# A change to a kernel

A Trainium2 kernel in Tile. Each change is traced through the code before it is run; then its result is given, and at the end why.

## The inputs

From the reference program:

~~~python
kernel_name = 'mk_prb_d1_jaxref_r4_c800f6'
_drawn_inputs = setup_inputs
def setup_inputs(seed: int=0):
    np.random.seed(seed)
    _w = jnp.asarray
    def _L0_attn_setup():
        import jax, jax.numpy as jnp
        import numpy as np
        B, S, D = (2, 512, 256)
        N_HEADS, N_KV_HEADS = (16, 4)
        HEAD_DIM = D // N_HEADS
        KV_GROUPS = N_HEADS // N_KV_HEADS
        ROPE_BASE = 10000.0
        def _apply_rope(t, cos, sin):
            t1, t2 = jnp.split(t, 2, axis=-1)
            return jnp.concatenate([t1 * cos - t2 * sin, t1 * sin + t2 * cos], axis=-1)
        key = jax.random.key(seed)
        ks = jax.random.split(key, 5)
        s = 0.02
        return {'x': jax.random.normal(ks[0], (B, S, D), dtype=jnp.float32), 'wq': jax.random.normal(ks[1], (D, D), dtype=jnp.float32) * s, 'wk': jax.random.normal(ks[2], (D, N_KV_HEADS * HEAD_DIM), dtype=jnp.float32) * s, 'wv': jax.random.normal(ks[3], (D, N_KV_HEADS * HEAD_DIM), dtype=jnp.float32) * s, 'wo': jax.random.normal(ks[4], (D, D), dtype=jnp.float32) * s}
    _L0_attn_in = _L0_attn_setup()
    def _L0_ffn_setup():
        import jax, jax.numpy as jnp
        import numpy as np
        B, N, D = (4, 512, 256)
        SPARSITY = 0.01
        key = jax.random.key(seed)
        k1, k2, k3 = jax.random.split(key, 3)
        x = jax.random.normal(k1, (B, N, D), dtype=jnp.float32)
        spatial = jax.random.normal(k2, (D, D), dtype=jnp.float32) * 0.02
        freq = jnp.fft.fft(spatial, axis=-1)
        k = int(D * SPARSITY)
        mag = jnp.abs(freq)
        kth = jax.lax.top_k(mag, k)[0][:, -1:]
        w_sparse = jnp.where(mag >= kth, freq, 0.0 + 0j)
        bias = jax.random.normal(k3, (D,), dtype=jnp.float32) * 0.01
        return {'x': x, 'w_freq_real': jnp.real(w_sparse).astype(jnp.float32), 'w_freq_imag': jnp.imag(w_sparse).astype(jnp.float32), 'bias': bias}
    _L0_ffn_in = _L0_ffn_setup()
    _d = {'L0_attn_x': _L0_attn_in['x'], 'L0_attn_wq': _L0_attn_in['wq'], 'L0_attn_wk': _L0_attn_in['wk'], 'L0_attn_wv': _L0_attn_in['wv'], 'L0_attn_wo': _L0_attn_in['wo'], 'L0_ffn_w_freq_real': _L0_ffn_in['w_freq_real'], 'L0_ffn_w_freq_imag': _L0_ffn_in['w_freq_imag'], 'L0_ffn_bias': _L0_ffn_in['bias']}
    _x0 = _d['L0_attn_x']
    _d['L0_attn_x'] = jax.random.normal(jax.random.fold_in(jax.random.key(seed), 1), (2, 2048, 256), dtype=_x0.dtype)
    del _x0
    return _d
def setup_inputs(seed=0):
    import zlib
    import numpy as np
    out = dict(_drawn_inputs(seed))
    spreads = {}
    factors = {'L0_attn_wq': 8.0,
     'L0_attn_wk': 8.0,
     'L0_attn_wv': 8.0,
     'L0_attn_wo': 8.0,
     'L0_ffn_bias': 27.383}
    for name, (base, spread) in spreads.items():
        noise = np.random.default_rng([zlib.crc32(name.encode()), seed]).standard_normal(out[name].shape)
        drawn = base * np.exp(spread * noise) if base else spread * noise
        out[name] = jnp.asarray(drawn.astype(out[name].dtype))
    for name, factor in factors.items():
        out[name] = (out[name] * factor).astype(out[name].dtype)
    return out
~~~

## The kernel

This version passes the check below. Lines that stand in the diff are not repeated here, as marked.

~~~python
from contextlib import ExitStack
import numpy as np
import concourse.bass as bass
import concourse.tile as tile
from concourse import mybir
from concourse.masks import make_identity
from concourse._compat import with_exitstack
F32 = mybir.dt.float32
BF16 = mybir.dt.bfloat16
AF = mybir.ActivationFunctionType
ALU = mybir.AluOpType
AX = mybir.AxisListType
PSUM = bass.MemoryType.PSUM
P = 128
EPS = 1e-5
NEG = -1e30
@with_exitstack
def tile_attn_plus_spectral_ffn(
    ctx: ExitStack,
    tc: tile.TileContext,
    x: bass.AP,
    wq: bass.AP,
    wk: bass.AP,
    wv: bass.AP,
    wo: bass.AP,
    w_re: bass.AP,
    w_im: bass.AP,
    bias: bass.AP,
    rope: bass.AP,
    dft: bass.AP,
# ... lines 31 to 37 stand in the diff
    NH = D // DH
    NG = NH // NKV
    KVD = NKV * DH
    QD = 32
# ... lines 42 to 83 stand in the diff
    nc.vector.tensor_copy(ident_h, ident)
    masks = []
    for name, sign in (("mask", 1), ("mask_t", -1)):
        m = const.tile([P, P], BF16, tag=name, name=name)
        nc.gpsimd.memset(m, 0.0)
        nc.gpsimd.affine_select(
            out=m, in_=m, pattern=[[-sign, P]], compare_op=ALU.is_ge, fill=NEG, base=0,
            channel_multiplier=sign,
        )
        masks.append(m)
# ... lines 94 to 147 stand in the diff
                        ps, w[:, c, cols], f[:, c, :],
# ... lines 149 to 364 stand in the diff
]
def _rope_table(s, half):
    freq = np.float32(1.0) / np.float32(10000.0) ** (
        np.arange(half, dtype=np.float32) / np.float32(half)
    )
    ang = (np.arange(s, dtype=np.float32)[:, None] * freq[None, :]).astype(np.float64)
    t = np.stack([np.cos(ang), np.sin(ang), -np.sin(ang)], axis=1).astype(np.float32)
    return np.ascontiguousarray(t.reshape(s // P, P, 3 * half).transpose(1, 0, 2)).reshape(P, -1)
def _dft_table(d):
    k = np.outer(np.arange(d), np.arange(d)) % d
    ang = 2.0 * np.pi * k / d
    return np.stack([np.cos(ang), np.sin(ang)]).astype(np.float32)
def kernel(**inputs):
    import concourse.bacc as _bacc
    from concourse.bass_utils import run_bass_kernel_spmd as _run
    nc = _bacc.Bacc("TRN2", target_bir_lowering=False, num_devices=1)
    arrays, args = {}, []
    def give(name, a):
        a = np.ascontiguousarray(a)
        arrays[name] = a
        args.append(nc.dram_tensor(name, a.shape, mybir.dt.from_np(a.dtype), kind="ExternalInput").ap())
    for name in _INS:
        give(f"in_{name}_dram", inputs[name])
    b, s, d = inputs["L0_attn_x"].shape
    give("rope_dram", _rope_table(s, 8))
    give("dft_dram", _dft_table(d))
    args.append(nc.dram_tensor("out_0_dram", (b, s, d), F32, kind="ExternalOutput").ap())
    with tile.TileContext(nc) as tc:
        tile_attn_plus_spectral_ffn(tc, *args)
    r = _run(nc, [arrays], core_ids=[0])
    return r.results[0]["out_0_dram"]
~~~

## The check

Each version is built for the chip and then run in the instruction-level simulator with its race detector on. The run must end, and the outputs must be finite and agree with the reference within bounds. A version can fail by a data race, a semaphore race, a deadlock, NaN or inf, wrong values, a read of memory that it has not written, or a refusal by the build. The simulator fills memory that was never written with NaN and refuses most reads of bytes that still belong to an earlier tile. Tile gives a tile its slot at its first write; tiles of one tag take their slots in the order in which the code first writes them, while other ready work may be reordered; a deadlock over slots is found when the kernel is built.

## Change 1, to the kernel above

~~~diff
--- before.py
+++ after.py
@@ -31,7 +31,8 @@
     out: bass.AP,
 ):
     nc = tc.nc
-    B, S, D = x.shape
+    _, S, D = x.shape
+    B = x.shape[0]
     DH = 16
     HALF = DH // 2
     NKV = wk.shape[1] // DH
@@ -42,42 +43,55 @@
     SB = 512
     NI = SB // P
     NJ = S // SB
-    NBLK = B * NJ
     NK = D // P
     SCALE = DH ** -0.5
-    NQK = NH + NKV
+    NC = NK + 1
+    HP = P // 2
+    QPART = "hhmhmlm"
+    KPART = "hmhlmhl"
+    KC = DH * len(QPART)
+    KA = KC + 3
+    blocks = [(b, j) for j in range(NJ) for b in range(B)]
+    NB = len(blocks)
+    at_block = {bj: n for n, bj in enumerate(blocks)}
     const = ctx.enter_context(tc.tile_pool(name="const", bufs=1))
-    work = ctx.enter_context(tc.tile_pool(name="work", bufs=3))
-    esp = ctx.enter_context(tc.tile_pool(name="es", bufs=6))
+    work = ctx.enter_context(tc.tile_pool(name="work", bufs=1))
+    ps_st = ctx.enter_context(tc.tile_pool(name="ps_st", bufs=3, space=PSUM))
     ps_s = ctx.enter_context(tc.tile_pool(name="ps_s", bufs=2, space=PSUM))
     ps_av = ctx.enter_context(tc.tile_pool(name="ps_av", bufs=1, space=PSUM))
-    ps_m = ctx.enter_context(tc.tile_pool(name="ps_m", bufs=3, space=PSUM))
-    def bank(name):
-        return ps_m.tile([P, 512], F32, tag="m", name=name)
-    xb = [const.tile([P, NI, D], F32, tag=f"x{n}", name=f"x{n}") for n in range(NBLK)]
-    for n in range(NBLK):
-        b, j = divmod(n, NJ)
-        nc.sync.dma_start(
-            out=xb[n], in_=x[b, j * SB : (j + 1) * SB, :].rearrange("(i p) d -> p i d", p=P)
-        )
-    wqkv = const.tile([P, NK, D + 2 * KVD], F32, name="wqkv")
-    at = 0
-    for w in (wq, wk, wv):
-        nc.scalar.dma_start(
-            out=wqkv[:, :, at : at + w.shape[1]], in_=w.rearrange("(c p) n -> p c n", p=P)
-        )
-        at += w.shape[1]
+    def pair_bank(name, dt=F32):
+        return ps_s.tile([P, 2, SB * 4 // mybir.dt.size(dt)], dt, tag="s", name=name)
+    order = ctx.enter_context(tc.manual_schedule())
+    def block_rows(n):
+        b, j = blocks[n]
+        return x[b, j * SB : (j + 1) * SB, :].rearrange("(i p) d -> p i d", p=P)
+    xt = {}
+    def load_x(n):
+        xt[n] = work.tile([P, NI, D], F32, tag="xt", bufs=2, name=f"xt{n}")
+        nc.sync.dma_start(out=xt[n], in_=block_rows(n))
+    load_x(0)
+    wq_sb = const.tile([P, NK, D], F32, name="wq_sb")
+    nc.scalar.dma_start(out=wq_sb, in_=wq.rearrange("(c p) n -> p c n", p=P))
+    wk_sb = const.tile([P, NK, KVD], F32, name="wk_sb")
+    nc.scalar.dma_start(out=wk_sb, in_=wk.rearrange("(c p) n -> p c n", p=P))
+    wv_sb = const.tile([P, NK, KVD], F32, name="wv_sb")
+    nc.scalar.dma_start(out=wv_sb, in_=wv.rearrange("(c p) n -> p c n", p=P))
     trig = const.tile([P, S // P, 3, HALF], F32, name="trig")
     nc.scalar.dma_start(out=trig, in_=rope.rearrange("p (t k d) -> p t k d", k=3, d=HALF))
+    xs = {}
+    load_x(1)
+    xs[1] = xt[1]
+    for n in range(2, NB):
+        xs[n] = work.tile([P, NI, D], F32, tag="es", bufs=6, name=f"xs{n}")
+        nc.sync.dma_start(out=xs[n], in_=block_rows(n))
     wo_sb = const.tile([P, NK, D], F32, name="wo_sb")
-    wre = const.tile([P, NK, D], F32, name="wre")
-    wim = const.tile([P, NK, D], F32, name="wim")
-    dc = const.tile([P, NK, D], F32, name="dc")
-    ds_ = const.tile([P, NK, D], F32, name="ds")
-    for t, src in ((wre, w_re), (wim, w_im), (dc, dft[0]), (ds_, dft[1]), (wo_sb, wo)):
-        nc.gpsimd.dma_start(out=t, in_=src.rearrange("(c p) n -> p c n", p=P))
     bias_sb = const.tile([P, D], F32, name="bias_sb")
     nc.gpsimd.dma_start(out=bias_sb, in_=bias.partition_broadcast(P))
+    nc.gpsimd.dma_start(out=wo_sb, in_=wo.rearrange("(c p) n -> p c n", p=P))
+    spec = {}
+    for name, src in (("wre", w_re), ("wim", w_im), ("dc", dft[0]), ("ds", dft[1])):
+        spec[name] = work.tile([P, NK, D], F32, tag="attT", bufs=4, name=name)
+        nc.gpsimd.dma_start(out=spec[name], in_=src.rearrange("(c p) n -> p c n", p=P))
     ident = const.tile([P, P], F32, name="ident")
     make_identity(nc, ident)
     ident_h = const.tile([P, P], BF16, name="ident_h")
@@ -94,54 +108,77 @@
     mask, mask_t = masks
     eps = const.tile([P, 1], F32, name="eps")
     nc.vector.memset(eps, EPS)
-    qkp = []
-    for i in range(NI):
-        t = const.tile([P, NQK, QD], F32, tag=f"qkp{i}", name=f"qkp{i}")
-        nc.vector.memset(t, 0.0)
-        nc.vector.memset(t[:, NH:NQK, DH : DH + 1], 1.0)
-        qkp.append(t)
-    mean = {}
-    rstd = {}
-    def row_stats(lo, hi):
-        m = (hi - lo) * NI
-        mv = const.tile([P, m, 2], F32, tag=f"mv{lo}", name=f"mv{lo}")
-        for n in range(lo, hi):
+    rstd, shift = {}, {}
+    def row_stats(blks, tiles):
+        m = len(blks) * NI
+        mv = const.tile([P, m, 2], F32, tag=f"mv{blks[0]}", name=f"mv{blks[0]}")
+        for k, n in enumerate(blks):
             for i in range(NI):
-                st = work.tile([P, 6], F32, tag="bn", name=f"bn{n}_{i}")
-                nc.vector.bn_stats(st, xb[n][:, i, :])
-                nc.vector.bn_aggr(mv[:, (n - lo) * NI + i, :], st)
-        sd = const.tile([P, m], F32, tag=f"sd{lo}", name=f"sd{lo}")
+                st = work.tile([P, 6], F32, tag="bn", bufs=3, name=f"bn{n}_{i}")
+                nc.vector.bn_stats(st, tiles[n][:, i, :])
+                nc.vector.bn_aggr(mv[:, k * NI + i, :], st)
+        sd = const.tile([P, m], F32, tag=f"sd{blks[0]}", name=f"sd{blks[0]}")
         nc.scalar.activation(sd, mv[:, :, 1], AF.Sqrt, bias=eps)
-        rs = const.tile([P, m], F32, tag=f"rs{lo}", name=f"rs{lo}")
+        rs = const.tile([P, m], F32, tag=f"rs{blks[0]}", name=f"rs{blks[0]}")
         nc.vector.reciprocal(rs, sd)
-        for n in range(lo, hi):
+        sh = const.tile([P, m], F32, tag=f"sh{blks[0]}", name=f"sh{blks[0]}")
+        nc.vector.scalar_tensor_tensor(sh, mv[:, :, 0], -1.0, rs, ALU.mult, ALU.mult)
+        for k, n in enumerate(blks):
             for i in range(NI):
-                at = (n - lo) * NI + i
-                mean[n, i] = mv[:, at, 0:1]
+                at = k * NI + i
                 rstd[n, i] = rs[:, at : at + 1]
+                shift[n, i] = sh[:, at : at + 1]
+    wp = const.tile([P, NK, NC, P], F32, name="wp")
+    def order_weights():
+        for f in range(2):
+            cols = slice(f * HP, (f + 1) * HP)
+            for k in range(NK):
+                nc.vector.tensor_copy(
+                    wp[:, k, 0:NK, cols].rearrange("p c (e h) -> p c e h", h=NKV),
+                    wq_sb[:, k, :].rearrange("p (c f h e) -> p f c e h", c=NK, f=2, h=NKV)[:, f],
+                )
+            nc.vector.tensor_copy(
+                wp[:, :, NK, cols].rearrange("p k (e h) -> p k e h", h=NKV),
+                wk_sb.rearrange("p k (h e) -> p k e h", h=NKV),
+            )
+    cs = const.tile([P, NJ, 2, SB], F32, name="cs")
+    def rotary_table(j):
+        ex = work.tile([P, NI, 2, P], F32, tag="raw", name=f"trx{j}")
+        for f in range(2):
+            for a, e, k in ((0, 0, 0), (0, 1, 0), (1, 0, 2), (1, 1, 1)):
+                at = f * HP + e * QD
+                nc.vector.tensor_copy(
+                    ex[:, :, a, at : at + QD].rearrange("p i (d h) -> p i d h", h=NKV),
+                    trig[:, j * NI : (j + 1) * NI, k, :]
+                    .unsqueeze(3)
+                    .to_broadcast([P, NI, HALF, NKV]),
+                )
+        ps = pair_bank(f"ps_tr{j}")
+        for i in range(NI):
+            for a in range(2):
+                nc.tensor.transpose(ps[:, a, i * P : (i + 1) * P], ex[:, i, a, :], ident)
+        nc.scalar.copy(cs[:, j, :, :], ps)
     mff = const.tile([P, NK, D], F32, name="mff")
     def spectral_matrix():
-        neg_s = const.tile([P, NK, D], F32, name="neg_s")
+        wre, wim, dc, ds_ = (spec[k] for k in ("wre", "wim", "dc", "ds"))
+        neg_s = work.tile([P, NK, D], F32, tag="den", bufs=2, name="neg_s")
+        at_ = work.tile([P, NK, D], F32, tag="den", bufs=2, name="at_")
+        et_ = work.tile([P, NK, D], F32, tag="avs", bufs=2, name="et_")
         nc.gpsimd.tensor_scalar(neg_s, ds_, -1.0, None, ALU.mult)
-        at_ = const.tile([P, NK, D], F32, name="at_")
-        et_ = const.tile([P, NK, D], F32, name="et_")
-        for o in range(NK):
+        pieces = []
+        def left(o, dst, parts):
             cols = slice(o * P, (o + 1) * P)
-            for dst, parts in (
-                (at_, ((wre, dc), (wim, ds_))),
-                (et_, ((wim, dc), (wre, neg_s))),
-            ):
-                ps = bank("ps_ff")[:, :D]
-                for a, (w, f) in enumerate(parts):
-                    for c in range(NK):
-                        nc.tensor.matmul(
-                            ps, w[:, c, cols], f[:, c, :],
-                            start=(a == 0 and c == 0), stop=(a == 1 and c == NK - 1),
-                        )
-                nc.scalar.mul(dst[:, o, :], ps, 1.0 / D)
-        for r in range(NK):
+            ps = pair_bank(f"ps_ff{o}")[:, 0, :D]
+            for a, (w, f) in enumerate(parts):
+                for c in range(NK):
+                    nc.tensor.matmul(
+                        ps, w[:, c, cols], f[:, c, :],
+                        start=(a == 0 and c == 0), stop=(a == 1 and c == NK - 1),
+                    )
+            nc.scalar.mul(dst[:, o, :], ps, 1.0 / D)
+        def right(r):
             cols = slice(r * P, (r + 1) * P)
-            ps = bank("ps_mff")[:, :D]
+            ps = pair_bank(f"ps_mff{r}")[:, 0, :D]
             for a, (w, f) in enumerate(((at_, dc), (et_, neg_s))):
                 for c in range(NK):
                     nc.tensor.matmul(
@@ -149,216 +186,309 @@
                         start=(a == 0 and c == 0), stop=(a == 1 and c == NK - 1),
                     )
             nc.scalar.copy(mff[:, r, :], ps)
-    kT, va, xnT, qT = {}, {}, {}, {}
-    def stage_a(n):
-        b, j = divmod(n, NJ)
-        kT[n] = const.tile([P, SB], F32, tag=f"kT{n}", name=f"kT{n}")
-        va[n] = const.tile([P, NI, NKV, QD], F32, tag=f"va{n}", name=f"va{n}")
-        xnT[n] = work.tile([P, NK, SB], F32, tag="xnT", name=f"xnT{n}")
-        qT[n] = work.tile([P, NG, SB], F32, tag="qT", name=f"qT{n}")
-        nc.gpsimd.memset(va[n], 1.0)
-        q1 = {}
-        def project(i):
-            rows = slice(i * P, (i + 1) * P)
-            xn = work.tile([P, D], F32, tag="xn", name=f"xn{n}_{i}")
-            nc.vector.tensor_scalar(
-                xn, xb[n][:, i, :], mean[n, i], rstd[n, i], ALU.subtract, ALU.mult
-            )
-            tp = bank(f"tpx{n}_{i}")
+        for o in range(NK):
+            pieces.append(lambda o=o: left(o, at_, ((wre, dc), (wim, ds_))))
+            pieces.append(lambda o=o: left(o, et_, ((wim, dc), (wre, neg_s))))
+        for r in range(NK):
+            pieces.append(lambda r=r: right(r))
+        return pieces
+    xnT, va, kst, qst = {}, {}, {}, {}
+    def project(n):
+        b, j = blocks[n]
+        eng = nc.vector if n < 2 else nc.gpsimd
+        t = {}
+        def norm():
+            t["xn"] = xt[n]
+            for i in range(NI):
+                eng.tensor_scalar(
+                    t["xn"][:, i, :], xt[n][:, i, :], rstd[n, i], shift[n, i], ALU.mult, ALU.add
+                )
+            va[n] = const.tile([P, NI, NKV, QD], F32, tag=f"va{n}", name=f"va{n}")
+            nc.gpsimd.memset(va[n], 1.0)
+            kst[n] = const.tile([P, NKV, SB], BF16, tag=f"kst{n}", name=f"kst{n}")
+            nc.gpsimd.memset(kst[n][96:P, :, :], 1.0)
+            for g in range(NG):
+                qst[n, g] = work.tile([P, NKV, SB], BF16, tag="qst", bufs=8, name=f"qst{n}_{g}")
+        def transpose_x():
+            xnT[n] = work.tile([P, NK, SB], F32, tag="xnT", bufs=3, name=f"xnT{n}")
+            ps = pair_bank(f"ps_x{n}")
             for c in range(NK):
-                nc.tensor.transpose(tp[:, c * P : (c + 1) * P], xn[:, c * P : (c + 1) * P], ident)
-            nc.scalar.copy(
-                xnT[n][:, :, rows], tp[:, : NK * P].rearrange("p (c s) -> p c s", c=NK)
-            )
-            pj = bank(f"pj{n}_{i}")
-            nw = D + 2 * KVD
-            for c in range(NK):
-                nc.tensor.matmul(
-                    pj[:, :nw], xnT[n][:, c, rows], wqkv[:, c, :],
-                    start=(c == 0), stop=(c == NK - 1),
-                )
-            nc.scalar.copy(
-                va[n][:, i, :, 0:DH],
-                pj[:, D + KVD : nw].rearrange("p (h d) -> p h d", d=DH),
-            )
-            t = j * NI + i
-            def tr(which, reps):
-                return trig[:, t, which : which + 1, :].to_broadcast([P, reps, HALF])
-            ra = work.tile([P, NQK, 2, HALF], F32, tag="ra", name=f"ra{n}_{i}")
-            rb = work.tile([P, NQK, 2, HALF], F32, tag="rb", name=f"rb{n}_{i}")
-            qk = pj[:, : D + KVD].rearrange("p (h e d) -> p h e d", e=2, d=HALF)
-            nc.vector.tensor_tensor(
-                ra.rearrange("p h e d -> p (h e) d"),
-                pj[:, : D + KVD].rearrange("p (m d) -> p m d", d=HALF),
-                tr(0, 2 * NQK), ALU.mult,
-            )
-            nc.vector.tensor_tensor(rb[:, :, 0, :], qk[:, :, 1, :], tr(2, NQK), ALU.mult)
-            nc.vector.tensor_tensor(rb[:, :, 1, :], qk[:, :, 0, :], tr(1, NQK), ALU.mult)
-            nc.gpsimd.tensor_tensor(
-                qkp[i][:, :, 0:DH],
-                ra.rearrange("p h e d -> p h (e d)"),
-                rb.rearrange("p h e d -> p h (e d)"),
-                ALU.add,
-            )
-            tk = bank(f"tk{n}_{i}")
-            nc.tensor.transpose(
-                tk[:, :P], qkp[i][:, NH:NQK, :].rearrange("p h d -> p (h d)"), ident
-            )
-            nc.vector.tensor_copy(kT[n][:, rows], tk[:, :P])
-            tq = bank(f"tq{n}_{i}")
-            transpose_q(tq, i)
-            q1[i] = work.tile([P, NG, P], F32, tag="q1", name=f"q1_{n}_{i}")
-            nc.scalar.copy(q1[i].rearrange("p g s -> p (g s)"), tq)
-        def transpose_q(ps, i):
-            for g in range(NG):
-                nc.tensor.transpose(
-                    ps[:, g * P : (g + 1) * P],
-                    qkp[i][:, g * NKV : (g + 1) * NKV, :].rearrange("p h d -> p (h d)"),
-                    ident,
-                )
-        mx = {}
-        def row_max(i, g, c):
-            if i not in mx:
-                mx[i] = work.tile([P, NH, NJ], F32, tag="mx", name=f"mx{n}_{i}")
-            wd = SB if c < j else (i + 1) * P
-            for h in range(NKV):
-                rows = slice(QD * h, QD * h + DH)
-                ps = bank(f"sm{n}_{i}_{g}_{c}_{h}")
-                nc.tensor.matmul(
-                    ps[:, :wd], q1[i][rows, g, :], kT[n - j + c][rows, :wd],
-                    start=True, stop=(c < j),
-                )
-                if c == j:
-                    nc.tensor.matmul(
-                        ps[:, wd - P : wd], ident_h, mask, start=False, stop=True
-                    )
-                nc.vector.tensor_reduce(
-                    mx[i][:, g * NKV + h, c : c + 1], ps[:, :wd], AX.X, ALU.max
-                )
-        def finish(i):
-            nc.vector.tensor_reduce(
-                qkp[i][:, 0:NH, DH : DH + 1], mx[i][:, :, : j + 1], AX.X, ALU.max, negate=True
-            )
-            tq = bank(f"tr{n}_{i}")
-            transpose_q(tq, i)
-            nc.scalar.copy(
-                qT[n][:, :, i * P : (i + 1) * P], tq.rearrange("p (g s) -> p g s", g=NG)
-            )
-        units = []
-        for i in range(NI):
-            units.append(lambda i=i: project(i))
-            for g in range(NG):
-                for c in range(j + 1):
-                    units.append(lambda i=i, g=g, c=c: row_max(i, g, c))
-            units.append(lambda i=i: finish(i))
-        units.append(
-            lambda: nc.gpsimd.tensor_tensor(
-                xb[n], xb[n], bias_sb.unsqueeze(1).to_broadcast([P, NI, D]), ALU.add
-            )
-        )
-        return units
-    def stage_b(n):
-        b, j = divmod(n, NJ)
-        nt = (j + 1) * NI
-        att = work.tile([P, NI, D], F32, tag="att", bufs=2, name=f"att{n}")
-        units = []
-        def group(g):
-            av = []
-            es = {}
-            def scores(t):
-                lo = max(0, t - j * NI) * P
-                kb, kc = kT[n - j + t // NI], (t % NI) * P
-                for pr in range(NKV // 2):
-                    ps = ps_s.tile([P, 2, SB], F32, tag="s", name=f"s{n}_{g}_{t}_{pr}")
-                    for e in range(2):
-                        h = 2 * pr + e
-                        rows = slice(QD * h, QD * h + DH + 1)
-                        nc.tensor.matmul(
-                            ps[:, e, lo:], kb[rows, kc : kc + P], qT[n][rows, g, lo:],
-                            start=True, stop=(t < j * NI),
-                        )
-                        if t >= j * NI:
-                            nc.tensor.matmul(
-                                ps[:, e, lo : lo + P], ident_h, mask_t, start=False, stop=True
-                            )
-                    et = esp.tile([P, 2, SB], F32, tag="es", name=f"es{n}_{g}_{t}_{pr}")
-                    nc.scalar.activation(et[:, :, lo:], ps[:, :, lo:], AF.Exp, scale=SCALE)
-                    es[t, pr] = et
-            def values(t):
-                if t == 0:
-                    av.append(ps_av.tile([P, SB], F32, tag="av", name=f"av{n}_{g}"))
-                lo = max(0, t - j * NI) * P
-                for h in range(NKV):
-                    nc.tensor.matmul(
-                        av[0][QD * h : QD * (h + 1), lo:],
-                        va[n - j + t // NI][:, t % NI, h, :],
-                        es[t, h // 2][:, h % 2, lo:],
-                        start=(t == 0), stop=(t == nt - 1),
-                    )
-            def normalize():
-                av_sb = work.tile([P, SB], F32, tag="av_sb", bufs=2, name=f"avs{n}_{g}")
-                nc.vector.tensor_copy(av_sb, av[0])
-                tp = bank(f"tpa{n}_{g}")
                 for i in range(NI):
                     nc.tensor.transpose(
-                        tp[:, i * P : (i + 1) * P], av_sb[:, i * P : (i + 1) * P], ident
+                        ps[:, c, i * P : (i + 1) * P], t["xn"][:, i, c * P : (c + 1) * P], ident
                     )
-                heads = tp.rearrange("p (i h d) -> p i h d", i=NI, d=QD)
-                rec = work.tile([P, NI, NKV], F32, tag="rec", bufs=2, name=f"rec{n}_{g}")
-                nc.vector.reciprocal(rec, heads[:, :, :, DH])
-                nc.vector.tensor_tensor(
-                    att[:, :, g * KVD : (g + 1) * KVD].rearrange("p i (h d) -> p i h d", d=DH),
-                    heads[:, :, :, 0:DH],
-                    rec.unsqueeze(3).to_broadcast([P, NI, NKV, DH]),
-                    ALU.mult,
+            nc.scalar.copy(xnT[n], ps)
+        def features(ps, c):
+            for k in range(NK):
+                nc.tensor.matmul(
+                    ps, wp[:, k, c, :], xnT[n][:, k, :], start=(k == 0), stop=(k == NK - 1)
                 )
-            def step(t):
-                if t < nt:
-                    scores(t)
-                if t > 0:
-                    values(t - 1)
-            for t in range(nt + 1):
-                units.append(lambda t=t: step(t))
-            units.append(normalize)
-        def output(i):
-            rows = slice(i * P, (i + 1) * P)
-            tp = bank(f"tpo{n}_{i}")
-            for c in range(NK):
+        def proj_q(c):
+            if c == 0:
+                t["raw"] = work.tile([P, NC, SB], F32, tag="raw", name=f"raw{n}")
+            ps = pair_bank(f"ps_q{n}_{c}")[:, 0, :]
+            features(ps, c)
+            nc.scalar.copy(t["raw"][:, c, :], ps)
+        def proj_k():
+            proj_q(NK)
+            t["sw"] = work.tile([P, NC, SB], F32, tag="sw", name=f"sw{n}")
+            for at in range(0, P, HP):
+                one, two = slice(at, at + QD), slice(at + QD, at + HP)
+                nc.sync.dma_start(out=t["sw"][one, :, :], in_=t["raw"][two, :, :])
+                nc.sync.dma_start(out=t["sw"][two, :, :], in_=t["raw"][one, :, :])
+        def proj_v():
+            ps = pair_bank(f"ps_v{n}")[:, 0, :]
+            pv = ps[:, : NI * KVD].rearrange("p (i n) -> p i n", i=NI)
+            for i in range(NI):
+                for k in range(NK):
+                    nc.tensor.matmul(
+                        pv[:, i, :], xnT[n][:, k, i * P : (i + 1) * P], wv_sb[:, k, :],
+                        start=(k == 0), stop=(k == NK - 1),
+                    )
+            nc.scalar.copy(va[n][:, :, :, 0:DH], pv.rearrange("p i (h d) -> p i h d", d=DH))
+        def table(a):
+            return cs[:, j, a, :].unsqueeze(1).to_broadcast([P, NC, SB])
+        def rot_a():
+            t["ra"] = work.tile([P, NC, SB], F32, tag="ra", name=f"ra{n}")
+            eng.tensor_tensor(t["ra"], t["raw"], table(0), ALU.mult)
+        def rot_b():
+            eng.tensor_tensor(t["sw"], t["sw"], table(1), ALU.mult)
+        def rot_c():
+            eng.tensor_tensor(t["raw"], t["ra"], t["sw"], ALU.add)
+        def stack(part):
+            src = t["part"][:, "hml".index(part), :, :]
+            for a in range(len(QPART)):
+                rows = slice(a * DH, (a + 1) * DH)
+                if KPART[a] == part:
+                    nc.sync.dma_start(out=kst[n][rows, :, :], in_=src[0:HP, NK, :])
+                for g in range(NG):
+                    if QPART[a] == part:
+                        at = g % 2 * HP
+                        nc.sync.dma_start(
+                            out=qst[n, g][rows, :, :], in_=src[at : at + HP, g // 2, :]
+                        )
+        def part_h():
+            t["part"] = work.tile([P, 3, NC, SB], BF16, tag="part", name=f"part{n}")
+            eng.tensor_copy(t["part"][:, 0], t["raw"])
+            stack("h")
+        def part_r():
+            eng.tensor_tensor(t["ra"], t["raw"], t["part"][:, 0], ALU.subtract)
+        def part_m():
+            eng.tensor_copy(t["part"][:, 1], t["ra"])
+            stack("m")
+        def part_l():
+            eng.tensor_tensor(t["part"][:, 2], t["ra"], t["part"][:, 1], ALU.subtract)
+            stack("l")
+        return [
+            norm, transpose_x, lambda: proj_q(0), lambda: proj_q(1), proj_k, proj_v, rot_a, rot_b, rot_c,
+            part_h, part_r, part_m, part_l,
+        ]
+    units = [(n, g) for n in range(NB) for g in range(NG)]
+    def maxima(n, g):
+        b, j = blocks[n]
+        t = {}
+        slots = []
+        def row_max(i, k, pr):
+            if "mx" not in t:
+                t["mx"] = work.tile([P, NI, NKV, NJ], F32, tag="mx", bufs=3, name=f"mx{n}_{g}")
+            wd = SB if k < j else (i + 1) * P
+            ps = pair_bank(f"sm{n}_{g}_{i}_{k}_{pr}")
+            for e in range(2):
+                h = 2 * pr + e
+                nc.tensor.matmul(
+                    ps[:, e, :wd],
+                    qst[n, g][0:KC, h, i * P : (i + 1) * P],
+                    kst[at_block[b, k]][0:KC, h, :wd],
+                    start=True, stop=(k < j),
+                )
+                if k == j:
+                    nc.tensor.matmul(
+                        ps[:, e, wd - P : wd], ident_h, mask, start=False, stop=True
+                    )
+            nc.vector.tensor_reduce(
+                t["mx"][:, i, 2 * pr : 2 * pr + 2, k], ps[:, :, :wd], AX.X, ALU.max
+            )
+        def parts():
+            nm = work.tile([P, NI, NKV], F32, tag="nm", bufs=2, name=f"nm{n}_{g}")
+            nc.vector.tensor_reduce(
+                nm, t["mx"][:, :, :, : j + 1], AX.X, ALU.max, negate=True
+            )
+            t["np"] = work.tile([P, NI, 3, NKV], BF16, tag="np", bufs=2, name=f"np{n}_{g}")
+            nc.vector.tensor_copy(t["np"][:, :, 0, :], nm)
+            nc.vector.tensor_tensor(nm, nm, t["np"][:, :, 0, :], ALU.subtract)
+            nc.vector.tensor_copy(t["np"][:, :, 1, :], nm)
+            nc.vector.tensor_tensor(t["np"][:, :, 2, :], nm, t["np"][:, :, 1, :], ALU.subtract)
+        def spread():
+            ps = pair_bank(f"ps_m{n}_{g}", BF16)
+            for i in range(NI):
                 nc.tensor.transpose(
-                    tp[:, c * P : (c + 1) * P], att[:, i, c * P : (c + 1) * P], ident
+                    ps[0 : 3 * NKV, 0, i * P : (i + 1) * P],
+                    t["np"][:, i, :, :].rearrange("p a h -> p (a h)"),
+                    ident_h,
                 )
-            attT = work.tile([P, NK * P], F32, tag="attT", bufs=2, name=f"attT{n}_{i}")
-            nc.vector.tensor_copy(attT, tp[:, : NK * P])
-            po = bank(f"po{n}_{i}")
-            pairs = [(xnT[n][:, c, rows], mff[:, c, :]) for c in range(NK)]
-            pairs += [(attT[:, c * P : (c + 1) * P], wo_sb[:, c, :]) for c in range(NK)]
-            for a, (lhs, rhs) in enumerate(pairs):
-                nc.tensor.matmul(
-                    po[:, :D], lhs, rhs, start=(a == 0), stop=(a == len(pairs) - 1)
-                )
-            o = work.tile([P, D], F32, tag="o", name=f"o{n}_{i}")
-            nc.vector.tensor_tensor(o, po[:, :D], xb[n][:, i, :], ALU.add)
-            nc.sync.dma_start(out=out[b, j * SB + i * P : j * SB + (i + 1) * P, :], in_=o)
-        for g in range(NG):
-            group(g)
+            mt = work.tile([3 * NKV, SB], BF16, tag="mt", bufs=2, name=f"mt{n}_{g}")
+            nc.scalar.copy(mt, ps[0 : 3 * NKV, 0, :SB])
+            nc.sync.dma_start(
+                out=qst[n, g][KC:KA, :, :],
+                in_=mt,
+            )
         for i in range(NI):
-            units.append(lambda i=i: output(i))
-        return units
-    def interleave(one, other):
-        done = 0
-        for a, unit in enumerate(one):
-            unit()
-            upto = (a + 1) * len(other) // len(one)
-            for u in other[done:upto]:
-                u()
-            done = upto
-    row_stats(0, 1)
-    for unit in stage_a(0):
-        unit()
-    row_stats(1, NBLK)
-    spectral_matrix()
-    for n in range(NBLK):
-        interleave(stage_b(n), stage_a(n + 1) if n + 1 < NBLK else [])
+            for k in range(j + 1):
+                for pr in range(NKV // 2):
+                    slots.append(lambda i=i, k=k, pr=pr: row_max(i, k, pr))
+        return slots, parts, spread
+    es, av = {}, {}
+    def scores(u, t, pr):
+        n, g = units[u]
+        b, j = blocks[n]
+        kb = kst[at_block[b, t // NI]]
+        kc = (t % NI) * P
+        lo = max(0, t - j * NI) * P
+        es[u, t, pr] = work.tile([P, 2, SB], F32, tag="es", bufs=6, name=f"es{u}_{t}_{pr}")
+        for e in range(2):
+            h = 2 * pr + e
+            ps = ps_st.tile([P, SB], F32, tag="st", name=f"st{u}_{t}_{h}")
+            nc.tensor.matmul(
+                ps[:, lo:], kb[0:KA, h, kc : kc + P], qst[n, g][0:KA, h, lo:],
+                start=True, stop=(t < j * NI),
+            )
+            if t >= j * NI:
+                nc.tensor.matmul(ps[:, lo : lo + P], ident_h, mask_t, start=False, stop=True)
+            nc.scalar.activation(es[u, t, pr][:, e, lo:], ps[:, lo:], AF.Exp, scale=SCALE)
+    def values(u, t):
+        n, g = units[u]
+        b, j = blocks[n]
+        nt = (j + 1) * NI
+        if t == 0:
+            av[u] = ps_av.tile([P, SB], F32, tag="av", name=f"av{u}")
+        lo = max(0, t - j * NI) * P
+        for h in range(NKV):
+            nc.tensor.matmul(
+                av[u][QD * h : QD * (h + 1), lo:],
+                va[at_block[b, t // NI]][:, t % NI, h, :],
+                es[u, t, h // 2][:, h % 2, lo:],
+                start=(t == 0), stop=(t == nt - 1),
+            )
+    attT, den = {}, {}
+    def gather(u):
+        n, g = units[u]
+        c, half = divmod(g * KVD, P)
+        if half == 0:
+            attT[n, c] = work.tile([P, SB], F32, tag="attT", bufs=4, name=f"attT{n}_{c}")
+            den[n, c] = work.tile([P, SB], F32, tag="den", bufs=2, name=f"den{n}_{c}")
+        sb = work.tile([P, SB], F32, tag="avs", bufs=2, name=f"avs{u}")
+        nc.scalar.copy(sb, av[u])
+        for h in range(NKV):
+            rows = slice(half + h * DH, half + (h + 1) * DH)
+            at = h * QD
+            nc.sync.dma_start(out=attT[n, c][rows, :], in_=sb[at : at + DH, :])
+            nc.sync.dma_start(out=den[n, c][rows, :], in_=sb[at + DH : at + QD, :])
+    def divide(n, c):
+        nc.vector.reciprocal(den[n, c], den[n, c])
+        nc.gpsimd.tensor_tensor(attT[n, c], attT[n, c], den[n, c], ALU.mult)
+    xr = {}
+    def residual(n, r):
+        b, j = blocks[n]
+        xr[n, r] = work.tile([P, 2, D], F32, tag="xr", bufs=3, name=f"xr{n}_{r}")
+        at = j * SB + 2 * r * P
+        nc.sync.dma_start(
+            out=xr[n, r], in_=x[b, at : at + 2 * P, :].rearrange("(i p) d -> p i d", p=P)
+        )
+        nc.gpsimd.tensor_tensor(
+            xr[n, r], xr[n, r], bias_sb.unsqueeze(1).to_broadcast([P, 2, D]), ALU.add
+        )
+    def output(n, i):
+        b, j = blocks[n]
+        r, e = divmod(i, 2)
+        po = pair_bank(f"po{n}_{i}")[:, 0, :D]
+        cols = slice(i * P, (i + 1) * P)
+        pairs = [(xnT[n][:, c, cols], mff[:, c, :]) for c in range(NK)]
+        pairs += [(attT[n, c][:, cols], wo_sb[:, c, :]) for c in range(NK)]
+        for a, (lhs, rhs) in enumerate(pairs):
+            nc.tensor.matmul(po, lhs, rhs, start=(a == 0), stop=(a == len(pairs) - 1))
+        nc.vector.tensor_tensor(xr[n, r][:, e, :], po, xr[n, r][:, e, :], ALU.add)
+        if e == 1:
+            at = j * SB + 2 * r * P
+            nc.sync.dma_start(
+                out=out[b, at : at + 2 * P, :].rearrange("(i p) d -> p i d", p=P), in_=xr[n, r]
+            )
+    LEAD = 1.3
+    LAG = 2
+    steps = [(u, t) for u, (n, g) in enumerate(units) for t in range((blocks[n][1] + 1) * NI)]
+    first = {}
+    for at, (u, t) in enumerate(steps):
+        first.setdefault(u, at)
+    first[len(units)] = len(steps)
+    todo = {}
+    def when(at, what):
+        todo.setdefault(at, []).append(what)
+    def step_at(units_done):
+        u = min(max(units_done, 0.0), float(len(units)))
+        k = min(int(u), len(units) - 1)
+        return first[k] + (u - k) * (first[k + 1] - first[k])
+    made = [maxima(n, g) for n, g in units]
+    a_list, a_upto = [], [0]
+    for u, (slots, parts, spread) in enumerate(made):
+        for k, s in enumerate(slots):
+            a_list.append(s)
+            if u and k == 1:
+                a_list.append(made[u - 1][2])
+        a_list.append(parts)
+        a_upto.append(len(a_list))
+    a_list.append(made[-1][2])
+    a_upto[-1] = len(a_list)
+    def a_target(units_done):
+        u = min(units_done, float(len(units)))
+        k = min(int(u), len(units) - 1)
+        return int(a_upto[k] + (u - k) * (a_upto[k + 1] - a_upto[k]))
+    row_stats([0], xt)
+    order_weights()
+    rotary_table(0)
+    pieces = project(0)
+    for piece in pieces[:6] + spectral_matrix() + pieces[6:]:
+        piece()
+    row_stats(list(range(1, NB)), xs)
+    for n in range(1, NB):
+        lo = max(0.0, step_at(NG * n - LEAD - 3.2))
+        hi = max(lo + 4.0, step_at(NG * n - LEAD - 0.4))
+        pieces = project(n)
+        for k, piece in enumerate(pieces):
+            when(int(lo + (hi - lo) * k / len(pieces)), piece)
+        if n + 1 < NB:
+            when(int(lo + (hi - lo) * 2 / len(pieces)), lambda n=n: load_x(n + 1))
+        if n % B == 0:
+            when(int(max(0, lo - 3)), lambda j=n // B: rotary_table(j))
+    for u, (n, g) in enumerate(units):
+        end = first[u + 1]
+        when(end + LAG - 1, lambda u=u: gather(u))
+        if (g + 1) * KVD % P == 0:
+            when(end + LAG + 2, lambda n=n, c=g * KVD // P: divide(n, c))
+        if g == NG - 1:
+            for r in range(NI // 2):
+                when(end + LAG + r, lambda n=n, r=r: residual(n, r))
+            for i in range(NI):
+                when(end + LAG + 4 + i, lambda n=n, i=i: output(n, i))
+    done = 0
+    def run_a(upto):
+        nonlocal done
+        while done < upto:
+            a_list[done]()
+            done += 1
+    run_a(a_target(LEAD))
+    last = max(max(todo), len(steps) + LAG)
+    for at in range(last + 1):
+        if at < len(steps):
+            u, t = steps[at]
+            frac = u + (t + 1) / (first[u + 1] - first[u])
+            upto = a_target(frac + LEAD)
+            scores(u, t, 0)
+        if 0 <= at - LAG < len(steps):
+            values(*steps[at - LAG])
+        if at < len(steps):
+            scores(u, t, 1)
+            run_a(upto)
+        for what in todo.get(at, []):
+            what()
 _INS = [
     "L0_attn_x", "L0_attn_wq", "L0_attn_wk", "L0_attn_wv", "L0_attn_wo",
     "L0_ffn_w_freq_real", "L0_ffn_w_freq_imag", "L0_ffn_bias",
~~~

### Trace

1. Hunks in order.
 - Shape header: `_, S, D = x.shape`, `B = x.shape[0]`.
 - Constants, pools and loads: `blocks` ordered by j, PSUM tags "st" 3, "s" 2 pairs, "av" 1, `manual_schedule`. `xs` borrows tag "es", the spectral inputs borrow "attT".
 - Stats, weights and tables: `shift`, `wp`, `cs`, with scratch in "raw". The spectral matrix borrows "den" and "avs".
 - `project`: bf16 stacks `kst`, `qst`, filled by SBUF-to-SBUF DMAs.
 - `maxima`, `scores`, `values`, `gather`, `divide`, `residual`, `output`.
 - The hand schedule: `steps`, `todo`, `a_list`.

2. Numbers: B=2, S=2048, D=256, NJ=4, NB=8, NK=2, NC=3, NG=4, NKV=4, KVD=64, KC=112, KA=115, 32 units. Units 0-7 have 4 steps, 8-15 have 8, 16-23 have 12, 24-31 have 16. `first[8]`=32, `first[16]`=96.

3. PSUM: 3 + 2·2 + 1 = 8 banks. The BF16 `pair_bank` is [P,2,1024], also 4 KiB. Each half of a pair is one bank and no matmul output exceeds 512 fp32. It fits exactly.

4. SBUF is close, so bytes are added.
 - const: wq 2048, wk 512, wv 512, trig 1536, wo 2048, bias 1024, ident 512, ident_h 256, masks 512, eps 32, stats 128+608, wp 3072, cs 16384, mff 2048, va 16384, kst 32768. Sum 80384.
 - work: xt 8192, es 24576, attT 8192, bn 96, raw 6144, den 4096, avs 4096, xnT 12288, sw 6144, ra 6144, part 9216, qst 32768, mx 768, nm 128, np 192, mt 2048, xr 6144. Sum 131232.
 - Total 211616 with 32-byte rounding. The Trainium skill's SBUF page gives about 208 KiB usable, 212992. A little over 1 KiB is left, so it fits.

5. Feature layout. Column c·128+f·64+h·16+e of `wq_sb` goes to `wp[:, k, c, f*64+e*4+h]`, so group g=2c+f occupies rows f·64 on, in (e h) order. `stack` reads `src[at : at + HP, g // 2, :]`, [64,512], into `qst[n, g][rows, :, :]`, [16,4,512]. Walked in order, source row e·4+h lands at partition e, slot h: right. Does one side step partitions in a later dimension? As written each side keeps its partitions in dim 0. The DMA page reports copies whose sides split dims differently (DRAM to DRAM). Whether the builder insists on equal shapes cannot be read here; element counts match (64·512 = 16·4·512, and 12·512 = 3·4·512 for `mt`). A residual risk.

6. Rotary. `proj_k` swaps 32-row halves into `sw` after all three `raw` columns are written. `cs[:, j, 0]` is cos; `cs[:, j, 1]` holds k=2 (-sin) for the first half and k=1 (sin) for the second. `raw*cos + sw*table` gives t1·cos−t2·sin and t2·cos+t1·sin. Correct.

7. Precision. Pairs of "hhmhmlm" and "hmhlmhl" are hh, hm, mh, hl, mm, lh, ml: a three-part bf16 product short of negligible terms. The negative maximum enters as three bf16 parts at rows 112-114 against ones. The `kst` memset of rows 96:128 precedes the DMA of rows 96:112 in code, and both are tracked writes, so the ones survive in 112-114 only. Rows 115 on are not read.

8. Is `qst[112:115]` written before `scores(u)` reads it? `spread(u)` stands third in unit u+1's list, at index `a_upto[u+1]+2`, so `upto` must reach `a_upto[u+1]+3` by the step before `first[u]`.
 - Start: `a_target(1.3)`, `a_upto` = 0, 9, 19, 29...; 9+0.30000000000000004·10 gives 12. Index 11 is spread(0): done.
 - u=1: 2.3−2 = 0.2999999999999998, times 10 is 3−2^-49; 19 plus that is 22−2^-49, halfway between 22−2^-48 and 22, and ties go to even, 22. spread(1), index 21, runs.
 - u=2: 29+3−2^-49 ties to 32. u=3: 39+3 rounds to 42, as the spacing there is 2^-47; u=4 to 6 likewise.
 - u=7 on: unit length at least 18, 0.3·18=5.4, above 3.
 - u=31: `min` caps at 32, all of `a_list`. The margin is thin but holds.

9. Do maxima precede their projection? Unit 4's slots start when frac+1.3 > 4, at step 10. `project(1)` spans lo=0, hi=9.2, its last piece at step 8. In general the projection ends near 4n−1.7 units and maxima begin at 4n−1.3. Closed.

10. Slot cycles, with issue in code order.
 - "raw", bufs=1: `rotary_table(1)` at step 11, after project(1) ends at 8 and before project(2) at 14. Table 2 at 57, project(3) ends at 48. Table 3 at 135, project(5) ends at 121.
 - "xt": `load_x(2)` at step 1 needs xt0, last read in `transpose_x` of block 0. Fine.
 - "qst", 8: block 2's `part_h` at step 21; units 0-3 finish scores at 15. Block 3 at 44 against 31; block 4 at 75 against 63.
 - "xnT", 3: block 3 at 31, outputs of block 0 at 22-25.
 - "es", 6: xs2..xs7 are last read by `row_stats` before step 0. In steady state the order scores 0, values(at−2), scores 1 keeps five or six live.
 - "av", 1: the last values of u come at end+1, `gather(u)` follows in that step's todo, and the next unit's values start at end+2.
 - "attT", "den", "avs": borrowed tiles are finished by `spectral_matrix`; `divide` at end+4 and `output` from end+6 precede reuse. "xr", 3: each is stored by end+9.
 No later release waits behind an earlier allocation.

11. Reads of unwritten bytes: `es` is written and read only from `lo`; `av` at t=0 has lo=0, covering all columns with `start=True`. `va` keeps ones in columns 16-31, giving 16 copies of the denominator, which `gather` moves to `den` rows matching `attT`. `row_max` reduces only `:wd`; `parts` reads only `: j + 1`. Closed.

12. Written-bits: in `proj_v` the four groups share a bank, but each finishes before the next `start=True`; the PSUM page says only bits are cleared, data stay. `values` keeps four heads in separate quadrants. Safe.

13. Engines: GpSimd touches only SBUF (`norm`, rotations, `divide`, `residual`). PSUM writes come from TensorE, the bf16 transpose into even unit-step runs. Vector instructions take at most one PSUM input. Partition starts are 0 or 96 on compute engines; odd starts such as row 112 or 16 are reached by DMA alone. Legal.

14. Weighing: no certain fault. The riskiest new access is the `scores` read of rows 112-114, closed by `if u and k == 1` with `LEAD = 1.3` as worked in step 8. The residue is the unequal DMA shapes and the narrow SBUF margin, both build refusals. The forecast is a pass.

Verdict before the run: it passes the check (chance of passing: 80 in 100).

### Result

The version passed the check. It also gave the right result on a Trainium2 chip.

## Why change 1 passed

A near version deadlocked:

~~~text
DeadlockException: Deadlock detected!
Tile sm4_1_3_1_1_4577 (needed by I-4578, InstMatmult from kernel.py::300) is waiting for a slot of tag 's' of pool 'ps_s' (bufs=2); all of that tag's slots are held by po3_0_4554, ps_kv5_4521.
If the tiles on a line above must be live at the same time, raise bufs= for their tag or give some of them another tag.
  line 528, in kernel: with tile.TileContext(nc) as tc:
~~~

From that version to this one (the hunks that bear on the fault; 11 others are left out):

~~~diff
--- before.py
+++ after.py
@@ -221,21 +224,20 @@
                     ps, wp[:, k, c, :], xnT[n][:, k, :], start=(k == 0), stop=(k == NK - 1)
                 )
-        def proj_q0():
-            t["raw"] = work.tile([P, NC, SB], F32, tag="raw", name=f"raw{n}")
-            t["ps"] = pair_bank(f"ps_q{n}")
-            features(t["ps"][:, 0, :], 0)
-        def proj_q1():
-            features(t["ps"][:, 1, :], 1)
-            nc.scalar.copy(t["raw"][:, 0:NK, :], t["ps"])
+        def proj_q(c):
+            if c == 0:
+                t["raw"] = work.tile([P, NC, SB], F32, tag="raw", name=f"raw{n}")
+            ps = pair_bank(f"ps_q{n}_{c}")[:, 0, :]
+            features(ps, c)
+            nc.scalar.copy(t["raw"][:, c, :], ps)
         def proj_k():
-            t["ps"] = pair_bank(f"ps_kv{n}")
-            features(t["ps"][:, 0, :], NK)
-            nc.scalar.copy(t["raw"][:, NK, :], t["ps"][:, 0, :])
+            proj_q(NK)
             t["sw"] = work.tile([P, NC, SB], F32, tag="sw", name=f"sw{n}")
-            hp = P // 2
-            nc.sync.dma_start(out=t["sw"][0:hp, :, :], in_=t["raw"][hp:P, :, :])
-            nc.sync.dma_start(out=t["sw"][hp:P, :, :], in_=t["raw"][0:hp, :, :])
+            for at in range(0, P, HP):
+                one, two = slice(at, at + QD), slice(at + QD, at + HP)
+                nc.sync.dma_start(out=t["sw"][one, :, :], in_=t["raw"][two, :, :])
+                nc.sync.dma_start(out=t["sw"][two, :, :], in_=t["raw"][one, :, :])
         def proj_v():
-            pv = t["ps"][:, 1, : NI * KVD].rearrange("p (i n) -> p i n", i=NI)
+            ps = pair_bank(f"ps_v{n}")[:, 0, :]
+            pv = ps[:, : NI * KVD].rearrange("p (i n) -> p i n", i=NI)
             for i in range(NI):
                 for k in range(NK):
@@ -282,5 +281,5 @@
             stack("l")
         return [
-            norm, transpose_x, proj_q0, proj_q1, proj_k, proj_v, rot_a, rot_b, rot_c,
+            norm, transpose_x, lambda: proj_q(0), lambda: proj_q(1), proj_k, proj_v, rot_a, rot_b, rot_c,
             part_h, part_r, part_m, part_l,
         ]
@@ -400,19 +398,15 @@
             xr[n, r], xr[n, r], bias_sb.unsqueeze(1).to_broadcast([P, 2, D]), ALU.add
         )
-    po = {}
     def output(n, i):
         b, j = blocks[n]
         r, e = divmod(i, 2)
-        if e == 0:
-            po[n, r] = pair_bank(f"po{n}_{r}")
+        po = pair_bank(f"po{n}_{i}")[:, 0, :D]
         cols = slice(i * P, (i + 1) * P)
         pairs = [(xnT[n][:, c, cols], mff[:, c, :]) for c in range(NK)]
         pairs += [(attT[n, c][:, cols], wo_sb[:, c, :]) for c in range(NK)]
         for a, (lhs, rhs) in enumerate(pairs):
-            nc.tensor.matmul(
-                po[n, r][:, e, :D], lhs, rhs, start=(a == 0), stop=(a == len(pairs) - 1)
-            )
+            nc.tensor.matmul(po, lhs, rhs, start=(a == 0), stop=(a == len(pairs) - 1))
+        nc.vector.tensor_tensor(xr[n, r][:, e, :], po, xr[n, r][:, e, :], ALU.add)
         if e == 1:
-            nc.vector.tensor_tensor(xr[n, r], po[n, r][:, :, :D], xr[n, r], ALU.add)
             at = j * SB + 2 * r * P
             nc.sync.dma_start(
@@ -438,5 +432,5 @@
         for k, s in enumerate(slots):
             a_list.append(s)
-            if u and k == 3:
+            if u and k == 1:
                 a_list.append(made[u - 1][2])
         a_list.append(parts)
~~~

The easiest place to break is tag "s" of `ps_s`, two slots shared by projections, maxima, spreads and outputs under `manual_schedule`. Here every `pair_bank` is taken, filled and drained inside one closure: `proj_q` ends in `nc.scalar.copy(t["raw"][:, c, :], ps)`, `proj_v` takes its own `ps_v` bank, and `output` adds `po` into `xr` at once. No slot stays held between scheduled pieces, so later work never waits on an instruction behind it.

The near version kept three kinds of `pair_bank` tile across pieces: `ps_q` from `proj_q0` to `proj_q1`, `ps_kv` from `proj_k` to `proj_v`, and `po[n, r]` from output i=2r to i=2r+1. The last two meet in the deadlock. Recounted with the printed schedule, block 5's `proj_k` falls at step 101 and its `proj_v` at 104, while block 3's outputs 0 and 1 fall at 102 and 103. At step 103 `run_a` asks for block 4, group 1 maxima before the `todo` entries. Both slots are held and both releases come later in the order. The message names exactly `sm4_1_3_1_1` against `po3_0` and `ps_kv5`. The deciding rule, a tag slot released only after its tile's last access, comes from the code and the message.

The same diff moves the spread to `k == 1`. With `k == 3`, spread(0) sits at index 13, past the 12 entries run before step 0, so `scores` would have preceded its rows 112-114 (not run).

The trace in hindsight. The forecast was right. Step 8 closes one real risk by sound arithmetic (12, 22, 32, 42). Step 10 walks most work tags and "av" but never tag "s", where the near version broke, so the main reason is missing. Step 7, "the ones survive in 112-114 only": the memset covers rows 96:P and the DMA replaces only 96:112, so the ones survive in rows 112-127; only 112-114 of them are read, so its conclusion holds. Step 9, "at step 10": target 39.5 truncates to 39, so unit 4's first slot runs at step 11; its conclusion holds. Step 10, "five or six live": the code order holds three to five "es" tiles. Step 13, "Partition starts are 0 or 96 on compute engines": `values` also writes at `QD * h`, hence 32 and 64. The SBUF sum of 211616 recounts. The pass and the chip result settle step 5's doubt on unequal DMA shapes and step 4's narrow margin.

To carry over. When a hand-ordered schedule shares a small PSUM tag, check for every tile of that tag whether its last read lies in the same scheduled piece as its first write. Where it does not, count how many such tiles are held when another piece asks for a slot.
